# Layer-1 attention: transposed keys are copied once, then rounded and split in two halves over successive tiles; both key buffers are zeroed by the vector engine

A Trainium2 kernel in raw Bass, reviewed for correctness before it was run.

## The reference

~~~python
import numpy as np
import jax
import jax.numpy as jnp
def _softmax(x, axis=-1):
    return jax.nn.softmax(x, axis=axis)
def _gelu(x):
    return jax.nn.gelu(x, approximate=True)
def _silu(x):
    return jax.nn.silu(x)
def _sigmoid(x):
    return jax.nn.sigmoid(x)
def _layernorm(x, axis=-1, eps=1e-05):
    m = jnp.mean(x, axis=axis, keepdims=True)
    v = jnp.var(x, axis=axis, keepdims=True)
    return (x - m) / jnp.sqrt(v + eps)
def _scatter_add(tgt, idx, src, axis=0):
    return tgt.at[idx].add(src)
def _segment_sum(src, seg, n):
    return jax.ops.segment_sum(src, seg, n)
kernel_name = 'mk_prb_d2_jaxref_r4_3f01c6'
def setup_inputs(seed: int=0):
    np.random.seed(seed)
    _w = jnp.asarray
    def _L0_attn_setup():
        import jax, jax.numpy as jnp
        import numpy as np
        D_MODEL = 256
        D_QK = 256
        H = 16
        HEAD_DIM = D_QK // H
        V_DIM = D_MODEL // H
        B, S = (2, 512)
        key = jax.random.key(seed)
        ks = jax.random.split(key, 9)
        sd = 1.0 / np.sqrt(D_MODEL)
        return {'x': jax.random.normal(ks[0], (B, S, D_MODEL), dtype=jnp.float32), 'Wqk_w': jax.random.normal(ks[1], (2 * D_QK, D_MODEL), dtype=jnp.float32) * sd, 'Wqk_b': jax.random.normal(ks[2], (2 * D_QK,), dtype=jnp.float32) * 0.01, 'Wv_w': jax.random.normal(ks[3], (D_MODEL, D_MODEL), dtype=jnp.float32) * sd, 'Wv_b': jax.random.normal(ks[4], (D_MODEL,), dtype=jnp.float32) * 0.01, 'Wn_w': jax.random.normal(ks[5], (H, D_MODEL), dtype=jnp.float32) * sd, 'Wn_b': jax.random.normal(ks[6], (H,), dtype=jnp.float32) * 0.01, 'Wo_w': jax.random.normal(ks[7], (D_MODEL, D_MODEL), dtype=jnp.float32) * sd, 'Wo_b': jax.random.normal(ks[8], (D_MODEL,), dtype=jnp.float32) * 0.01}
    _L0_attn_in = _L0_attn_setup()
    def _L0_ffn_setup():
        import jax, jax.numpy as jnp
        import numpy as np
        E = 32
        K = 4
        H = 256
        I = 128
        B, S = (2, 512)
        T = B * S
        C = 256
        ROUTED_SCALE = 1.0
        def _silu_and_mul(gu):
            g, u = jnp.split(gu, 2, axis=-1)
            return jax.nn.silu(g) * u
        key = jax.random.key(seed)
        ks = jax.random.split(key, 6)
        s = 0.02
        return {'hidden_states': jax.random.normal(ks[0], (B, S, H), jnp.float32), 'gate_w': jax.random.normal(ks[1], (E, H), jnp.float32) * s, 'w_gate_up': jax.random.normal(ks[2], (E, H, 2 * I), jnp.float32) * s, 'w_down': jax.random.normal(ks[3], (E, I, H), jnp.float32) * s, 'shared_w_gate_up': jax.random.normal(ks[4], (H, 2 * I), jnp.float32) * s, 'shared_w_down': jax.random.normal(ks[5], (I, H), jnp.float32) * s}
    _L0_ffn_in = _L0_ffn_setup()
    def _L1_attn_setup():
        import jax, jax.numpy as jnp
        import numpy as np
        B, T, D = (4, 2048, 256)
        H = 16
        HD = D // H
        TOP_K = 64
        key = jax.random.key(seed)
        ks = jax.random.split(key, 6)
        x = jax.random.normal(ks[0], (B, T, D), dtype=jnp.float32)
        Wq = jax.random.normal(ks[1], (D, D), dtype=jnp.float32) * 0.02
        Wk = jax.random.normal(ks[2], (D, D), dtype=jnp.float32) * 0.02
        Wv = jax.random.normal(ks[3], (D, D), dtype=jnp.float32) * 0.02
        Wo = jax.random.normal(ks[4], (D, D), dtype=jnp.float32) * 0.02
        w_score = jax.random.normal(ks[5], (HD,), dtype=jnp.float32) * 0.02
        return {'x': x, 'Wq': Wq, 'Wk': Wk, 'Wv': Wv, 'Wo': Wo, 'w_score': w_score}
    _L1_attn_in = _L1_attn_setup()
    def _L1_ffn_setup():
        import jax, jax.numpy as jnp
        import numpy as np
        DIM = 256
        HIDDEN = 768
        SCALE = 1.0 / 127.0
        def _dequant(w_int, dtype):
            return w_int.astype(dtype) * jnp.asarray(SCALE, dtype)
        key = jax.random.key(seed)
        k_x, k_g, k_u, k_d = jax.random.split(key, 4)
        x = jax.random.normal(k_x, (4, 512, DIM), dtype=jnp.float32)
        w_gate = jax.random.randint(k_g, (HIDDEN, DIM), -127, 128, dtype=jnp.int32)
        w_up = jax.random.randint(k_u, (HIDDEN, DIM), -127, 128, dtype=jnp.int32)
        w_down = jax.random.randint(k_d, (DIM, HIDDEN), -127, 128, dtype=jnp.int32)
        return {'x': x, 'w_gate': w_gate, 'w_up': w_up, 'w_down': w_down}
    _L1_ffn_in = _L1_ffn_setup()
    _d = {'L0_attn_x': _L0_attn_in['x'], 'L0_attn_Wqk_w': _L0_attn_in['Wqk_w'], 'L0_attn_Wqk_b': _L0_attn_in['Wqk_b'], 'L0_attn_Wv_w': _L0_attn_in['Wv_w'], 'L0_attn_Wv_b': _L0_attn_in['Wv_b'], 'L0_attn_Wn_w': _L0_attn_in['Wn_w'], 'L0_attn_Wn_b': _L0_attn_in['Wn_b'], 'L0_attn_Wo_w': _L0_attn_in['Wo_w'], 'L0_attn_Wo_b': _L0_attn_in['Wo_b'], 'L0_ffn_gate_w': _L0_ffn_in['gate_w'], 'L0_ffn_w_gate_up': _L0_ffn_in['w_gate_up'], 'L0_ffn_w_down': _L0_ffn_in['w_down'], 'L0_ffn_shared_w_gate_up': _L0_ffn_in['shared_w_gate_up'], 'L0_ffn_shared_w_down': _L0_ffn_in['shared_w_down'], 'L1_attn_Wq': _L1_attn_in['Wq'], 'L1_attn_Wk': _L1_attn_in['Wk'], 'L1_attn_Wv': _L1_attn_in['Wv'], 'L1_attn_Wo': _L1_attn_in['Wo'], 'L1_attn_w_score': _L1_attn_in['w_score'], 'L1_ffn_w_gate': _L1_ffn_in['w_gate'], 'L1_ffn_w_up': _L1_ffn_in['w_up'], 'L1_ffn_w_down': _L1_ffn_in['w_down']}
    _x0 = _d['L0_attn_x']
    _d['L0_attn_x'] = jax.random.normal(jax.random.fold_in(jax.random.key(seed), 1), (8, 1024, 256), dtype=_x0.dtype)
    del _x0
    return _d
def reference(L0_attn_x, L0_attn_Wqk_w, L0_attn_Wqk_b, L0_attn_Wv_w, L0_attn_Wv_b, L0_attn_Wn_w, L0_attn_Wn_b, L0_attn_Wo_w, L0_attn_Wo_b, L0_ffn_gate_w, L0_ffn_w_gate_up, L0_ffn_w_down, L0_ffn_shared_w_gate_up, L0_ffn_shared_w_down, L1_attn_Wq, L1_attn_Wk, L1_attn_Wv, L1_attn_Wo, L1_attn_w_score, L1_ffn_w_gate, L1_ffn_w_up, L1_ffn_w_down):
    def _L0_attn_ref(x, Wqk_w, Wqk_b, Wv_w, Wv_b, Wn_w, Wn_b, Wo_w, Wo_b):
        import jax, jax.numpy as jnp
        import numpy as np
        D_MODEL = 256
        D_QK = 256
        H = 16
        HEAD_DIM = D_QK // H
        V_DIM = D_MODEL // H
        B, S = (2, 512)
        b, s, _ = x.shape
        qk = x @ Wqk_w.T + Wqk_b
        qk = qk.reshape(b, s, 2, H, HEAD_DIM)
        q, k = (qk[:, :, 0], qk[:, :, 1])
        v = (x @ Wv_w.T + Wv_b).reshape(b, s, H, V_DIM)
        n = jnp.exp(-(x @ Wn_w.T + Wn_b))
        kv = jnp.einsum('bshd,bsht->bshdt', k, v)
        kv = jnp.cumsum(kv, axis=1)
        out = jnp.einsum('bshd,bshdt->bsht', q, kv)
        out = n[..., None] * out
        out = out.reshape(b, s, D_MODEL)
        return out @ Wo_w.T + Wo_b
    def _L0_ffn_ref(hidden_states, gate_w, w_gate_up, w_down, shared_w_gate_up, shared_w_down):
        import jax, jax.numpy as jnp
        import numpy as np
        E = 32
        K = 4
        H = 256
        I = 128
        B, S = (2, 512)
        T = B * S
        C = 256
        ROUTED_SCALE = 1.0
        def _silu_and_mul(gu):
            g, u = jnp.split(gu, 2, axis=-1)
            return jax.nn.silu(g) * u
        b, s, h = hidden_states.shape
        x = hidden_states.reshape(-1, h)
        t = x.shape[0]
        logits = x @ gate_w.T
        probs = jax.nn.softmax(logits, axis=-1)
        topk_w, topk_idx = jax.lax.top_k(probs, K)
        topk_w = topk_w / jnp.sum(topk_w, axis=-1, keepdims=True)
        topk_w = topk_w * ROUTED_SCALE
        e_flat = topk_idx.reshape(-1)
        w_flat = topk_w.reshape(-1)
        t_flat = jnp.repeat(jnp.arange(t), K)
        order = jnp.argsort(e_flat)
        e_s, w_s, t_s = (e_flat[order], w_flat[order], t_flat[order])
        counts = jax.ops.segment_sum(jnp.ones_like(e_s), e_s, num_segments=E)
        starts = jnp.cumsum(counts) - counts
        pos = jnp.arange(t * K) - starts[e_s]
        slot = jnp.minimum(pos, C)
        buf = jnp.zeros((E, C + 1, h), x.dtype).at[e_s, slot].set(x[t_s])
        gu = jnp.einsum('ech,ehi->eci', buf[:, :C], w_gate_up)
        expert_out = jnp.einsum('eci,eih->ech', _silu_and_mul(gu), w_down)
        expert_out = jnp.pad(expert_out, ((0, 0), (0, 1), (0, 0)))
        gate = jnp.where(pos < C, w_s, 0.0)[:, None]
        routed = jnp.zeros_like(x).at[t_s].add(expert_out[e_s, slot] * gate)
        shared = _silu_and_mul(x @ shared_w_gate_up) @ shared_w_down
        return (routed + shared).reshape(b, s, h)
    def _L1_attn_ref(x, Wq, Wk, Wv, Wo, w_score):
        import jax, jax.numpy as jnp
        import numpy as np
        B, T, D = (4, 2048, 256)
        H = 16
        HD = D // H
        TOP_K = 64
        b, t, d = x.shape
        top_k = min(TOP_K, t)
        def proj(W):
            return jnp.einsum('btd,ed->bte', x, W).reshape(b, t, H, HD).transpose(0, 2, 1, 3)
        q = proj(Wq)
        k = proj(Wk)
        v = proj(Wv)
        idx_scores = jnp.einsum('bhtd,d->bht', k, w_score)
        _, top_idx = jax.lax.top_k(idx_scores, top_k)
        idx = top_idx[..., None]
        k_sparse = jnp.take_along_axis(k, idx, axis=2)
        v_sparse = jnp.take_along_axis(v, idx, axis=2)
        scale = HD ** (-0.5)
        scores = jnp.einsum('bhtd,bhkd->bhtk', q, k_sparse) * scale
        attn = jax.nn.softmax(scores, axis=-1)
        out = jnp.einsum('bhtk,bhkd->bhtd', attn, v_sparse)
        out = out.transpose(0, 2, 1, 3).reshape(b, t, d)
        return jnp.einsum('btd,ed->bte', out, Wo)
    def _L1_ffn_ref(x, w_gate, w_up, w_down):
        import jax, jax.numpy as jnp
        import numpy as np
        DIM = 256
        HIDDEN = 768
        SCALE = 1.0 / 127.0
        def _dequant(w_int, dtype):
            return w_int.astype(dtype) * jnp.asarray(SCALE, dtype)
        wg = _dequant(w_gate, x.dtype)
        wu = _dequant(w_up, x.dtype)
        wd = _dequant(w_down, x.dtype)
        gate = jnp.einsum('bsd,hd->bsh', x, wg)
        up = jnp.einsum('bsd,hd->bsh', x, wu)
        h = jax.nn.silu(gate) * up
        return jnp.einsum('bsh,dh->bsd', h, wd)
    x = L0_attn_x
    xn = _layernorm(x, axis=-1)
    x = x + _L0_attn_ref(xn, L0_attn_Wqk_w, L0_attn_Wqk_b, L0_attn_Wv_w, L0_attn_Wv_b, L0_attn_Wn_w, L0_attn_Wn_b, L0_attn_Wo_w, L0_attn_Wo_b) + _L0_ffn_ref(xn, L0_ffn_gate_w, L0_ffn_w_gate_up, L0_ffn_w_down, L0_ffn_shared_w_gate_up, L0_ffn_shared_w_down)
    xn = _layernorm(x, axis=-1)
    x = x + _L1_attn_ref(xn, L1_attn_Wq, L1_attn_Wk, L1_attn_Wv, L1_attn_Wo, L1_attn_w_score) + _L1_ffn_ref(xn, L1_ffn_w_gate, L1_ffn_w_up, L1_ffn_w_down)
    return x
_drawn_inputs = setup_inputs
def setup_inputs(seed=0):
    import zlib
    import numpy as np
    out = dict(_drawn_inputs(seed))
    spreads = {}
    factors = {'L0_attn_Wqk_b': 3.432,
     'L0_attn_Wv_b': 6.641,
     'L0_attn_Wn_b': 5.039,
     'L0_attn_Wo_b': 64.0,
     'L0_ffn_gate_w': 8.0,
     'L0_ffn_w_gate_up': 8.0,
     'L0_ffn_w_down': 8.0,
     'L0_ffn_shared_w_gate_up': 8.0,
     'L0_ffn_shared_w_down': 8.0,
     'L1_attn_Wq': 64.0,
     'L1_attn_Wk': 64.0,
     'L1_attn_Wv': 64.0,
     'L1_attn_Wo': 64.0,
     'L1_attn_w_score': 64.0}
    for name, (base, spread) in spreads.items():
        noise = np.random.default_rng([zlib.crc32(name.encode()), seed]).standard_normal(out[name].shape)
        drawn = base * np.exp(spread * noise) if base else spread * noise
        out[name] = jnp.asarray(drawn.astype(out[name].dtype))
    for name, factor in factors.items():
        out[name] = (out[name] * factor).astype(out[name].dtype)
    return out
~~~

## The kernel before

This version passed the check below.

Parts that the change does not touch are left out, as marked.

~~~python
from contextlib import ExitStack
import numpy as np
import concourse.bass as bass
from concourse import mybir
ALU = mybir.AluOpType
ACT = mybir.ActivationFunctionType
AX_X = mybir.AxisListType.X
F32 = mybir.dt.float32
BF16 = mybir.dt.bfloat16
F32R = mybir.dt.float32r
I32 = mybir.dt.int32
P = 128
BATCH, SEQ, D = 8, 1024, 256
TOKENS = BATCH * SEQ
NT = TOKENS // P
BT = SEQ // P
KC = D // P
H, HD = 16, 16
NE, TOPE, CAP = 32, 4, 256
EPS = 1e-5
BIG = 3.0e38
PK, PV, PQ, PN, PL, PW = 0, 256, 512, 768, 784, 816
XW = D + NE
DUMP = TOKENS
ROWS = TOKENS + P
_C = {}
# ... lines 27 to 32 left out
CW = _w
# ... lines 34 to 53 left out
class Chain:
# ... lines 55 to 60 left out
    def wait(self, k=None):
        self.eng.wait_ge(self.sem, self.base + (self.k if k is None else k))
LN_MARKS = 15
def tile_stats(dve, x_all, ln, tile0, k):
# ... lines 65 to 99 left out
def bcast(ap, axis, n):
    return ap.unsqueeze(axis).broadcast_to([*ap.shape[:axis], n, *ap.shape[axis:]])
def product_by_parts(pe, out, x_parts, w_parts, waits=()):
    passes = ((0, 0), (0, 1), (1, 0))
# ... lines 104 to 110 left out
def layer0_dense(nc, g, ins, dram):
    with ExitStack() as ctx:
        def sb(name, shape, dt=F32):
            return ctx.enter_context(nc.sbuf_tensor(name, shape, dt))
        def sem(name):
            return ctx.enter_context(nc.semaphore(name))
# ... lines 117 to 134 left out
        qbd = sb("qbd", [P, 2, KC, 8, P])
        at = sb("at", [P, 2, H, P])
        sbd = sb("sbd", [P, 2, KC, P])
        oT = sb("oT", [P, 2, KC, P])
# ... lines 139 to 269 left out
        def _(act):
            def norm(k, par, first):
                if not first:
                    act.wait_ge(t1_done, k - 1)
                    act.wait_ge(xn_stored[par], 16 * (k // 2) if isinstance(k, int) else 0)
                act.activation(xn[:, par, 0:D], x_all[:, k, :], ACT.Identity, bias=ln["nmr"][:, bass.ds(k, 1)],
                               scale=ln["rstd"][:, bass.ds(k, 1)]).then_inc(xn_done, 1)
            def put_xnT(m, par):
                act.wait_ge(t1_done, m + 1)
                turned = b_tg[:, 0:256].rearrange("p (k t) -> p k t", k=KC)
                act.copy(xnT_hi[:, par, :, :], turned)
                act.copy(xnT[:, par, :, :], turned).then_inc(xnT_done, 1)
            def put_qkT(n, par):
                act.wait_ge(t2_done, n + 1)
                act.copy(qkT[:, par, :, :], b_t2[:, :].rearrange("p (k t) -> p k t", k=4)).then_inc(qkT_done, 1)
            def exps(m, par):
                act.wait_ge(qin_done, m + 1)
# ... lines 287 to 292 left out
            def put_oT(n, par):
                act.wait_ge(o_done, n + 1)
                act.copy(oT[:, par, :, :], b_o[:, 0:256].rearrange("p (k t) -> p k t", k=KC)).then_inc(oT_done, 1)
            act.wait_ge(w_loaded, 16 * 7)
            act.copy(wproj_hi[:, :, :], wproj[:, :, :]).then_inc(w_hi_done, 1)
            act.wait_ge(ln_done, 1)
            norm(0, 0, True)
# ... lines 300 to 324 left out
        def _(dve):
            LN, KVQ, ROUTE = LN_MARKS, 0, 9
# ... lines 327 to 340 left out
            PER_TILE = 8
            def rest_of_xnT(m, par):
                dve.wait_ge(xnT_done, m + 1)
                dve.tensor_tensor(xnT_lo[:, par, :, :], xnT[:, par, :, :], xnT_hi[:, par, :, :].bitcast(F32),
                                  ALU.subtract).then_inc(xnT_lo_done, 1)
            def project(m, par):
                dve.wait_ge(kvp_done, m + 1)
# ... lines 348 to 393 left out
            def mask_scores(n, par, j):
                dve.wait_ge(a_done, 4 * n + j + 1)
                dve.tensor_tensor(at[:, par, 4 * j:4 * j + 4, :], b_a[j % 2][:, :].rearrange("p (h t) -> p h t", h=4),
                                  bcast(causal, 1, 4), ALU.mult).then_inc(am_done, 1)
            def residual(n):
# ... lines 399 to 403 left out
            dve.tensor_tensor(wproj_lo[:, :, :], wproj[:, :, :], wproj_hi[:, :, :].bitcast(F32),
                              ALU.subtract).then_inc(w_lo_done, 1)
            rest_of_xnT(0, 0)
            project(0, 0)
# ... lines 408 to 448 left out
        def _(pe):
# ... lines 450 to 497 left out
            def attend(n, par, c):
                pe.wait_ge(am_done, 4 * n + 6)
                for hf in range(KC):
                    cols = slice(hf * P, (hf + 1) * P)
                    if c > 0:
                        pe.matmul(b_o[:, cols], sbd[:, par, hf, :], qkT[:, par, hf, :], start=True, stop=False,
                                  skip_group_check=True)
                    for eo in range(2):
                        for pr in range(4):
                            last = pe.matmul(b_o[32 * pr:32 * pr + 32, cols],
                                             vz[:, par, 4 * hf + pr, 32 * eo:32 * eo + 32],
                                             at[:, par, 8 * hf + 2 * pr + eo, :], start=(c == 0 and eo == 0),
                                             stop=(eo == 1), skip_group_check=True)
                last.then_inc(o_done, 1)
# ... lines 512 to 549 left out
def expert_slots(nc, g, dram):
    with ExitStack() as ctx:
        def sb(name, shape, dt=F32):
            return ctx.enter_context(nc.sbuf_tensor(name, shape, dt))
        def sem(name):
            return ctx.enter_context(nc.semaphore(name))
# ... lines 556 to 578 left out
        table_moved = sem("table_moved")
        turned = sem("turned")
        rows_done = sem("rows_done")
        bstep = sem("bstep")
# ... lines 583 to 585 left out
        ediag = cst[:, _C["eown"][0]:_C["eown"][1]]
        slots_v = dram["slots"].rearrange("(p w) -> p w", p=P)
        slots_back = dram["slots"].rearrange("(f h e g l) -> f g e h l", f=2, h=8, e=8, g=4)
        def tiles(eng, body):
            body(0, True)
# ... lines 591 to 593 left out
        def _(dve):
# ... lines 595 to 634 left out
            dve.tensor_scalar(table[:, :, :], table[:, :, :], float(-P), None, ALU.add).then_inc(table_done, 1)
            dve.wait_ge(turned, 1)
            step.mark(dve.tensor_scalar(empty[:, :], banks[4][:, 0:2 * NE], 0.0,
                                        cst[:, _C["dump"][0]:_C["dump"][1]], ALU.is_lt, ALU.mult))
# ... lines 639 to 653 left out
        def _(pe):
# ... lines 655 to 667 left out
            pe.transpose(banks[4][:, 0:2 * NE], slots_t[:, :],
                         cst[0:2 * NE, _C["ident"][0]:_C["ident"][0] + 2 * NE]).then_inc(turned, 1)
        @block.sync
        def _(sp):
# ... lines 672 to 680 left out
EU = 8
AHEAD = 4
def routed_experts(nc, g, ins, dram):
    with ExitStack() as ctx:
        def sb(name, shape, dt=F32):
            return ctx.enter_context(nc.sbuf_tensor(name, shape, dt))
        def sem(name):
            return ctx.enter_context(nc.semaphore(name))
# ... lines 689 to 702 left out
        index_done = sem("index_done")
        turned = sem("xe_turned")
        xeT_done = sem("xeT_done")
        up_done = sem("up_done")
# ... lines 707 to 764 left out
        def _(act):
            def body(i, first, last):
                for k in range(EU):
                    e = i * EU + k
                    par = k % 2
                    act.wait_ge(turned, e + 1)
                    wait(act, up_done, e - 1)
                    act.copy(xeT[:, par, :, :], b_x[par][:, :].rearrange("p (k t) -> p k t", k=KC))\
                       .then_inc(xeT_done, 1)
                    act.wait_ge(up_done, e + 1)
# ... lines 775 to 794 left out
        def _(pe):
            def body(i, first, last):
                def turn(j, k):
# ... lines 798 to 801 left out
                    for kc in range(KC):
                        for hf in range(2):
                            op = pe.transpose(b_x[par][:, (2 * kc + hf) * P:(2 * kc + hf + 1) * P],
                                              xe[:, k, hf, kc * P:(kc + 1) * P], ident)
                    op.then_inc(turned, 1)
                def up(e, k):
                    par = k % 2
# ... lines 809 to 835 left out
ST = 4
NS = NT // ST
HID = 768
MC = HID // P
INT_SCALE = 1.0 / 127.0
TOPK = 64
NPAIR = BATCH * H // 2
def layer1_project(nc, g, ins, dram):
    with ExitStack() as ctx:
        def sb(name, shape, dt=F32):
            return ctx.enter_context(nc.sbuf_tensor(name, shape, dt))
        def sem(name):
            return ctx.enter_context(nc.semaphore(name))
# ... lines 849 to 867 left out
        xn_done = sem("xn1_done")
        turned = sem("xn1_turned")
        xst_done = sem("xst_done")
        xst_lo_done = sem("xst_lo_done")
# ... lines 872 to 892 left out
        def _(sp):
# ... lines 894 to 903 left out
            def body(b, first, last, load):
                if load:
                    load_x(b + 2)
                for c in range(BT):
# ... lines 908 to 910 left out
                    if c == 1 and not first:
                        store_score(b - 1, 1)
                    if c == ST + 1:
                        store_score(b, 0)
            body(0, True, False, True)
# ... lines 916 to 924 left out
        def _(act):
            def norm(n, par):
                wait(act, turned, n - 1)
                act.activation(xn[:, par, :], x_all[:, n, :], ACT.Identity, bias=ln["nmr"][:, bass.ds(n, 1)],
                               scale=ln["rstd"][:, bass.ds(n, 1)]).then_inc(xn_done, 1)
            def put(n, c):
                act.wait_ge(turned, n + 1)
                turned_x = b_t[c % 2][:, 0:256].rearrange("p (k t) -> p k t", k=KC)
                act.copy(xst_hi[:, c // ST, :, (c % ST) * P:(c % ST + 1) * P], turned_x).then_inc(xst_done, 1)
                act.copy(xnT[:, :, bass.ds(n * P, P)], turned_x).then_inc(kept, 1)
            def put_score(b, s):
                act.wait_ge(idx_done, 2 * b + s + 1)
                wait(act, score_stored[s], 16 * b)
                act.copy(score[:, s, :], b_i[s][0:H, :]).then_inc(score_done, 1)
            act.wait_ge(w_loaded, 32)
            act.copy(wkv_hi[:, :, :], wkv[:, :, :]).then_inc(w_hi_done, 1)
            act.wait_ge(ln_done, 1)
            norm(0, 0)
            norm(1, 1)
            put(0, 0)
            def body(b, first, last):
                for c in range(BT):
                    n = b * BT + c
                    if c == 0 and not first:
                        put_score(b - 1, 1)
                    if c == ST:
                        put_score(b, 0)
                    if c == BT - 2 and not last:
# ... lines 953 to 960 left out
        def _(dve):
# ... lines 962 to 966 left out
            dve.tensor_tensor(wkv_lo[:, :, :], wkv[:, :, :], wkv_hi[:, :, :].bitcast(F32),
                              ALU.subtract).then_inc(w_lo_done, 1)
            step.mark(dve.tensor_tensor(wprod[:, :, :].rearrange("p k (h e) -> p k h e", e=HD),
                                        wkv[:, :, 0:D].rearrange("p k (h e) -> p k h e", e=HD),
# ... lines 971 to 977 left out
            dve.tensor_tensor(widx_lo[:, :, :], widx[:, :, :], widx_hi[:, :, :].bitcast(F32),
                              ALU.subtract).then_inc(widx_done, 1)
            fixed = step.k
            def rest_of_x(n, c):
                dve.wait_ge(kept, n + 1)
                cols = slice((c % ST) * P, (c % ST + 1) * P)
                dve.tensor_tensor(xst_lo[:, c // ST, :, cols], xnT[:, :, bass.ds(n * P, P)],
                                  xst_hi[:, c // ST, :, cols].bitcast(F32), ALU.subtract).then_inc(xst_lo_done, 1)
            rest_of_x(0, 0)
            def body(b, first, last):
# ... lines 988 to 1006 left out
        def _(pe):
            def turn(n, c):
                pe.wait_ge(xn_done, n + 1)
                wait(pe, kept, n - 1)
                for k in range(KC):
                    op = pe.transpose(b_t[c % 2][:, k * P:(k + 1) * P], xn[:, c % 2, k * P:(k + 1) * P], ident)
                op.then_inc(turned, 1)
            def project(n, c):
                pe.wait_ge(xst_done, n + 1)
                wait(pe, kv_done, n - 3)
                cols = slice((c % ST) * P, (c % ST + 1) * P)
                product_by_parts(pe, b_kv[c % 4][:, :],
                                 [lambda k, p=p: p[:, c // ST, k, cols] for p in (xst_hi, xst_lo)],
                                 [lambda k, p=p: p[:, k, :] for p in (wkv_hi, wkv_lo)],
                                 (None, None, lambda: pe.wait_ge(xst_lo_done, n + 1))).then_inc(kvp_done, 1)
            def key_scores(b, s):
                pe.wait_ge(xst_lo_done, b * BT + (s + 1) * ST)
                wait(pe, score_done, 2 * b + s - 1)
                product_by_parts(pe, b_i[s][0:H, :], [lambda k, p=p: p[:, k, :] for p in (widx_hi, widx_lo)],
# ... lines 1026 to 1028 left out
            def body(b, first, last):
                for c in range(BT):
                    n = b * BT + c
                    if c == 0 and not first:
                        key_scores(b - 1, 1)
                    if c == ST:
                        if first:
                            pe.wait_ge(widx_done, 1)
# ... lines 1037 to 1042 left out
def layer1_ffn_and_keys(nc, g, ins, dram):
    with ExitStack() as ctx:
        def sb(name, shape, dt=F32):
            return ctx.enter_context(nc.sbuf_tensor(name, shape, dt))
        def sem(name):
            return ctx.enter_context(nc.semaphore(name))
# ... lines 1049 to 1112 left out
        def _(act):
            def round_x(t, par):
                act.copy(x_hi[:, par, :, :], xnT[:, :, bass.ds(t * 512, 512)]).then_inc(x_hi_done, 1)
            def whole_to_float(w, src, k, loaded):
                act.wait_ge(loaded, 16)
                act.copy(w[:, :, :], src.rearrange("p (k n) -> p k n", k=k)).then_inc(weights_done, 1)
            round_x(0, 0)
            whole_to_float(wg, scores_int, KC, wg_loaded)
            whole_to_float(wu, keys_int, KC, wu_loaded)
            def body(i, first, last):
                for s in range(2):
                    for m in range(MC):
# ... lines 1125 to 1133 left out
                        wait(act, down_done, 2 * (j - 2))
                        act.copy(h_hi[:, (s * MC + m) % 3, :], h[:, par, :]).then_inc(h_hi_done, 1)
                        if m == 1 and not (last and s == 1):
                            round_x(2 * i + s + 1, (s + 1) % 2)
            supertiles(act, body)
        @block.vector
        def _(dve):
            step = Chain(dve, estep)
            def rest_of_x(t, par):
                dve.wait_ge(x_hi_done, t + 1)
                dve.tensor_tensor(x_lo[:, par, :, :], xnT[:, :, bass.ds(t * 512, 512)],
                                  x_hi[:, par, :, :].bitcast(F32), ALU.subtract).then_inc(x_lo_done, 1)
            def choose_keys(r):
                src, dst = scores[:, r % 2, :], scores[:, (r + 1) % 2, :]
                if r == 0:
                    dve.wait_ge(scores_loaded, 16)
                else:
                    step.wait()
                step.mark(dve.max(best[:, r % 2, :], src))
# ... lines 1153 to 1168 left out
            def add(t, par, hf):
                dve.wait_ge(down_done, 2 * ((t + 1) * MC - 1) + hf + 1)
                rows = x_all[:, bass.ds(t * ST + 2 * hf, 2), :]
                dve.scalar_tensor_tensor(out=rows, in0=b_y[par][hf][:, :].rearrange("p (c n) -> p c n", c=2),
                                         scalar=INT_SCALE * INT_SCALE, in1=rows, op0=ALU.mult,
                                         op1=ALU.add).then_inc(x_done, 1)
            rest_of_x(0, 0)
            def body(i, first, last):
                for s in range(2):
                    for m in range(MC):
# ... lines 1179 to 1188 left out
                        dve.tensor_tensor(h_lo[:, third, :], h[:, par, :], h_hi[:, third, :].bitcast(F32),
                                          ALU.subtract).then_inc(h_lo_done, 1)
                        if first and j < TOPK // 8:
                            choose_keys(j)
# ... lines 1193 to 1232 left out
                        if first and s == 0 and m == 2:
                            pe.wait_ge(weights_done, 3)
                        if first and s == 1 and m == MC - 1:
                            pe.wait_ge(x_done, 2)
                            pe.wait_ge(key_row_done, 1)
                            pe.transpose(b_y[0][0][:, 0:P], key_row[:, :], ident).then_inc(key_turned, 1)
                        if not first and s == 0 and m == 2:
                            pe.wait_ge(key_rows_done, 2)
                        if m >= 2:
                            down(2 * i + s, s, m - 2)
                        elif not (first and s == 0):
                            down(2 * i + s - 1, (s + 1) % 2, m + MC - 2)
            supertiles(pe, body)
            for m in (MC - 2, MC - 1):
                down(NS - 1, 1, m)
KEY_PLACES = [(64 * j + 32 * pp, 64 * (1 - j) + 32 * pp, (j, slice(pp * P, (pp + 1) * P))) for j in range(2)
              for pp in range(2)]
def layer1_attention(nc, g, ins, out):
    with ExitStack() as ctx:
        def sb(name, shape, dt=F32):
            return ctx.enter_context(nc.sbuf_tensor(name, shape, dt))
        def sem(name):
            return ctx.enter_context(nc.semaphore(name))
        cst, x_all, xnT, keys = g["cst"], g["x_all"], g["xnT_all"], g["keys"]
        wq = sb("wq1_sb", [P, KC, D])
        wo = sb("wo1_sb", [P, KC, D])
        kz = sb("kz", [P, KC, 4, 32])
        kT = sb("kT1", [P, KC, P])
        kbd = sb("kbd", [P, 2, 4, 2, 2 * P], F32R)
        zero = sb("zero", [P, 1])
        vb = sb("vb", [P, 2, 8, 34])
        q_parts = sb("q_parts", [P, 2, 4, 512], F32R)
        smax = sb("smax", [P, 2, H])
        s_sb = sb("s_sb", [P, 2, H, TOPK])
        p_sb = sb("p_sb", [P, 2, H, TOPK])
        pT = sb("pT", [P, 2, 8, P])
        rden = sb("rden", [P, 2, H])
        att = sb("att", [P, 2, D])
        attT = sb("attT", [P, 2, KC, P])
        b_s, b_p, b_q, b_o, b_w = g["banks"][0:2], g["banks"][2:4], g["banks"][4], g["banks"][5], g["banks"][6]
        b_k = g["banks"][7]
        w_loaded = sem("w2_loaded")
        zero_done = sem("zero_done")
        kz_done = sem("kz_done")
        k_turned = sem("k_turned")
        kT_done = sem("kT_done")
        k_hi_done = sem("k_hi_done")
        q_hi_done = sem("q_hi_done")
        kbd_zero = [sem("kbd_zero0"), sem("kbd_zero1")]
        kbd_done = sem("kbd_done")
        vb_done = sem("vb_done")
        qp_done = sem("q1p_done")
        qT_done = sem("q1T_done")
        s_done = sem("s1_done")
        sub_done = sem("sub_done")
        exp_done = sem("exp_done")
        p_turned = sem("p_turned")
        pT_done = sem("pT_done")
        av_done = sem("av_done")
        att_done = sem("att_done")
        att_turned = sem("att_turned")
        attT_done = sem("attT_done")
        wo_done = sem("wo_done")
        out_done = sem("out_done")
# ... lines 1297 to 1321 left out
        def _(pool):
            pool.memset(zero[:, :], 0.0)
            pool.memset(vb[:, :, :, :], 0.0).then_inc(zero_done, 1)
            pool.wait_ge(zero_done, 1)
# ... lines 1326 to 1328 left out
            def body(i, first, last):
                for par in range(2):
                    b = 2 * i + par
                    kv = keys[:, bass.ds(b * 8, 8), :]
                    wait(pool, k_turned, b)
                    k_in = kv[:, :, 0:16].rearrange("p (k a) e -> p k a e", k=KC)
                    pool.tensor_tensor(kz[:, :, :, 0:16], k_in, low.unsqueeze(2).unsqueeze(3).broadcast_to(k_in.shape),
                                       ALU.mult)
                    pool.tensor_tensor(kz[:, :, :, 16:32], k_in,
                                       high.unsqueeze(2).unsqueeze(3).broadcast_to(k_in.shape),
                                       ALU.mult).then_inc(kz_done, 1)
                    wait(pool, av_done, (b - 1) * BT)
                    v_in = kv[:, :, 16:32]
                    pool.tensor_tensor(vb[:, par, :, 0:16], v_in, low.unsqueeze(2).broadcast_to(v_in.shape), ALU.mult)
                    pool.tensor_tensor(vb[:, par, :, 17:33], v_in, high.unsqueeze(2).broadcast_to(v_in.shape), ALU.mult)\
                        .then_inc(vb_done, 1)
                    if first and par == 0:
                        pool.tensor_copy(kbd[:, 1, :, :, :].rearrange("p a b c -> p (a b c)"),
                                         zero[:, :].broadcast_to([P, 16 * P])).then_inc(kbd_zero[1], 1)
            pairs_of_batches(pool, body)
        @block.scalar
        def _(act):
            def put_kT(b, par):
                act.wait_ge(k_turned, b + 1)
                wait(act, kbd_done, b)
                turned = b_k[:, 0:256].rearrange("p (k t) -> p k t", k=KC)
                if isinstance(b, int) and b < 2:
                    act.wait_ge(kbd_zero[b], 1)
                wait(act, s_done, 2 * BT * (b - 1))
                for at, twin, slots in KEY_PLACES:
                    act.copy(kbd[at:at + 32, par, slots[0]:4:2, 0, slots[1]], turned[at:at + 32, :, :])
                    act.copy(kbd[twin:twin + 32, par, slots[0]:4:2, 0, slots[1]], turned[at:at + 32, :, :])
                act.copy(kT[:, :, :], turned).then_inc(kT_done, 1)
            def put_q(q, par, k):
                act.wait_ge(qp_done, 2 * q + k + 1)
                act.activation(q_parts[0:64, par, 2 * k, :], b_q[0:64, :], ACT.Copy, scale=HD ** -0.5)
                act.activation(q_parts[64:P, par, 2 * k + 1, :], b_q[64:P, :], ACT.Copy,
                               scale=HD ** -0.5).then_inc(q_hi_done, 1)
            def exps(n, par):
                act.wait_ge(sub_done, 2 * n + 2)
                wait(act, p_turned, 2 * (n - 1))
                act.activation(p_sb[:, par, :, :], s_sb[:, par, :, :], ACT.Exp).then_inc(exp_done, 1)
            def put_pT(n, par):
                for hf in range(2):
                    act.wait_ge(p_turned, 2 * n + hf + 1)
                    wait(act, av_done, n - 1)
                    act.copy(pT[:, par, 4 * hf:4 * hf + 4, :], b_p[hf][:, :].rearrange("p (a t) -> p a t", a=4))\
                       .then_inc(pT_done, 1)
            def put_attT(n, par):
                act.wait_ge(att_turned, n + 1)
                wait(act, wo_done, n - 1)
                act.copy(attT[:, par, :, :], b_k[:, 256:512].rearrange("p (k t) -> p k t", k=KC))\
                   .then_inc(attT_done, 1)
            put_kT(0, 0)
            for k in range(KC):
                put_q(0, 0, k)
            exps(0, 0)
            def body(i, first, last):
                for c in range(2 * BT):
                    n = i * (2 * BT) + c
                    if c % BT == ST and not (last and c == BT + ST):
                        put_kT(2 * i + c // BT + 1, (c // BT + 1) % 2)
                    if c % ST < KC and not (last and c >= 2 * BT - ST):
                        put_q(4 * i + c // ST + 1, (c // ST + 1) % 2, c % ST)
                    put_pT(n, c % 2)
                    if not (last and c == 2 * BT - 1):
                        exps(n + 1, (c + 1) % 2)
                    if not (first and c < 2):
                        put_attT(n - 2, c % 2)
            pairs_of_batches(act, body)
            put_attT(NT - 2, 0)
            put_attT(NT - 1, 1)
        @block.vector
        def _(dve):
            dve.wait_ge(zero_done, 1)
            dve.tensor_copy(kbd[:, 0, :, :, :].rearrange("p a b c -> p (a b c)"),
                            zero[:, :].broadcast_to([P, 16 * P])).then_inc(kbd_zero[0], 1)
            def spread_keys(b, par):
                dve.wait_ge(kT_done, b + 1)
                for at, twin, slots in KEY_PLACES:
                    rounded = kbd[at:at + 32, par, slots[0]:4:2, 0, slots[1]].bitcast(F32)
                    for to in (at, twin):
                        op = dve.tensor_tensor(kbd[to:to + 32, par, slots[0]:4:2, 1, slots[1]], kT[at:at + 32, :, :],
                                               rounded, ALU.subtract)
                op.then_inc(kbd_done, 1)
            def rest_of_q(q, par, k):
                dve.wait_ge(q_hi_done, 2 * q + k + 1)
                for j, (at, twin) in enumerate(((0, 64), (64, 0))):
                    slot = 2 * k + j
                    op = dve.scalar_tensor_tensor(out=q_parts[twin:twin + 64, par, slot, :], in0=b_q[at:at + 64, :],
                                                  scalar=HD ** -0.5, in1=q_parts[at:at + 64, par, slot, :].bitcast(F32),
                                                  op0=ALU.mult, op1=ALU.subtract)
                op.then_inc(qT_done, 1)
            def subtract_max(n, par, k):
                heads = slice(8 * k, 8 * k + 8)
                sc = b_s[k][:, :].rearrange("p (h j) -> p h j", j=TOPK)
                step = Chain(dve, fstep, 2 * n + k)
                dve.wait_ge(s_done, 2 * n + k + 1)
                step.mark(dve.tensor_reduce(smax[:, par, heads], sc, AX_X, ALU.max))
                step.wait()
                wait(dve, exp_done, n - 1)
                dve.tensor_tensor(s_sb[:, par, heads, :], sc, bcast(smax[:, par, heads], 2, TOPK),
                                  ALU.subtract).then_inc(sub_done, 1)
            def normalise(n, par):
                dve.wait_ge(av_done, n + 1)
                wait(dve, att_turned, n - 1)
                o = b_o[:, 0:272].rearrange("p (a x e) -> p a x e", a=8, x=2)
                dve.reciprocal(rden[:, par, :].rearrange("p (a x) -> p a x", x=2), o[:, :, :, 16]).then_inc(rec_done, 1)
                dve.wait_ge(rec_done, n + 1)
                dve.tensor_tensor(att[:, par, :].rearrange("p (a x e) -> p a x e", a=8, x=2), o[:, :, :, 0:16],
                                  bcast(rden[:, par, :].rearrange("p (a x) -> p a x", x=2), 3, 16),
                                  ALU.mult).then_inc(att_done, 1)
            def residual(n):
                dve.wait_ge(wo_done, n + 1)
                dve.tensor_tensor(x_all[:, n, :], x_all[:, n, :], b_w[:, 0:256], ALU.add).then_inc(out_done, 1)
            for k in range(KC):
                rest_of_q(0, 0, k)
            spread_keys(0, 0)
            for k in range(2):
                subtract_max(0, 0, k)
            def body(i, first, last):
                for c in range(2 * BT):
                    n = i * (2 * BT) + c
                    if c % BT == ST and not (last and c == BT + ST):
                        spread_keys(2 * i + c // BT + 1, (c // BT + 1) % 2)
                    if not (last and c == 2 * BT - 1):
                        for k in range(2):
                            subtract_max(n + 1, (c + 1) % 2, k)
                    if c % ST < KC and not (last and c >= 2 * BT - ST):
                        rest_of_q(4 * i + c // ST + 1, (c // ST + 1) % 2, c % ST)
                    if not (first and c == 0):
                        normalise(n - 1, (c + 1) % 2)
                    if not (first and c < 3):
                        residual(n - 3)
            pairs_of_batches(dve, body)
            normalise(NT - 1, 1)
            for n in range(NT - 3, NT):
                residual(n)
        @block.tensor
        def _(pe):
            def turn_keys(b):
                pe.wait_ge(kz_done, b + 1)
                wait(pe, kT_done, b)
                for k in range(KC):
                    op = pe.transpose(b_k[:, k * P:(k + 1) * P], kz[:, k, :, :], ident)
                op.then_inc(k_turned, 1)
            def project_q(q, k):
# ... lines 1476 to 1480 left out
            def scores(n, c, bpar, q):
                if c % ST == 0:
                    pe.wait_ge(qT_done, 2 * q + 2)
                for k in range(KC):
                    wait(pe, sub_done, 2 * (n - 1) + k + 1)
                    for slot in (2 * k, 2 * k + 1):
                        for part in range(2):
                            op = pe.matmul(b_s[k][:, (slot % 2) * 256:(slot % 2 + 1) * 256],
                                           q_parts[:, c // ST % 2, slot, (c % ST) * P:(c % ST + 1) * P],
                                           kbd[:, bpar, slot, part, :], start=(part == 0), stop=(part == 1))
                    op.then_inc(s_done, 1)
            def turn_p(n, par):
# ... lines 1493 to 1507 left out
            def turn_att(n, par):
                pe.wait_ge(att_done, n + 1)
                wait(pe, attT_done, n)
                for k in range(KC):
                    op = pe.transpose(b_k[:, 256 + k * P:256 + (k + 1) * P], att[:, par, k * P:(k + 1) * P], ident)
                op.then_inc(att_turned, 1)
            def output(n, par):
                pe.wait_ge(attT_done, n + 1)
                wait(pe, out_done, n)
                for k in range(KC):
                    op = pe.matmul(b_w[:, 0:256], attT[:, par, k, :], wo[:, k, :], start=(k == 0), stop=(k == KC - 1))
                op.then_inc(wo_done, 1)
            pe.wait_ge(w_loaded, 32)
            turn_keys(0)
            for k in range(KC):
                project_q(0, k)
            pe.wait_ge(kbd_done, 1)
            scores(0, 0, 0, 0)
            def body(i, first, last):
                for c in range(2 * BT):
                    n = i * (2 * BT) + c
                    if c % BT == ST and not (last and c == BT + ST):
                        pe.wait_ge(attT_done, n - 2)
                        turn_keys(2 * i + c // BT + 1)
                    if c % ST < KC and not (last and c >= 2 * BT - ST):
                        project_q(4 * i + c // ST + 1, c % ST)
                    if not (last and c == 2 * BT - 1):
                        d = (c + 1) % (2 * BT)
                        if d % BT == 0:
                            pe.wait_ge(kbd_done, 2 * i + (c + 1) // BT + 1)
                        scores(n + 1, d, d // BT, 4 * i + (c + 1) // ST)
                    turn_p(n, c % 2)
                    if not (first and c == 0):
                        attend(n - 1, (c + 1) % 2, (c + 2 * BT - 1) % (2 * BT) // BT)
                    if c % BT == 0:
                        pe.wait_ge(vb_done, 2 * i + c // BT + 1)
                    if not (first and c < 3):
                        output(n - 3, (c + 1) % 2)
                    if c % BT == ST and not (last and c == BT + ST):
                        pe.wait_ge(kT_done, 2 * i + c // BT + 2)
                    if not (first and c < 2):
                        turn_att(n - 2, c % 2)
            pairs_of_batches(pe, body)
            attend(NT - 1, 1, 1)
            output(NT - 3, 1)
# ... lines 1553 to 1556 left out
def layers(nc, ins, out):
    with ExitStack() as ctx:
        def sb(name, shape, dt=F32):
            return ctx.enter_context(nc.sbuf_tensor(name, shape, dt))
        g = {"cst": sb("csts", [P, CW]), "x_all": sb("x_all", [P, NT, D]),
# ... lines 1562 to 1564 left out
             "banks": [ctx.enter_context(nc.psum_tensor(f"bank{i}", [P, 512], F32)) for i in range(8)]}
        dram = {"xrows": nc.dram_tensor("xrows", (ROWS, XW), F32).ap(),
                "x1": nc.dram_tensor("x1_sum", (ROWS, D), F32).ap(),
                "slots": nc.dram_tensor("slot_table", (NE * CAP,), F32).ap(),
                "kvrows": nc.dram_tensor("kvrows", (TOKENS * H, 2 * HD), F32).ap(),
                "scores": nc.dram_tensor("key_scores", (BATCH * H, SEQ), F32).ap()}
        with ExitStack() as c0:
            g["place"] = c0.enter_context(nc.sbuf_tensor("place", [P, NT, NE], F32))
            g["slot_rows"] = c0.enter_context(nc.sbuf_tensor("slot_rows", [P, 2 * NE], I32))
# ... lines 1574 to 1581 left out
def kernel(**inputs):
# ... lines 1583 to 1588 left out
    arrays = {
# ... lines 1590 to 1592 left out
        "bproj": np.tile(np.concatenate(biases), (P, 1)),
        "wo": a["L0_attn_Wo_w"].T,
        "bo": np.tile(a["L0_attn_Wo_b"], (P, 1)),
# ... lines 1596 to 1600 left out
        "wsc": np.tile(a["L1_attn_w_score"], (P, 1)),
# ... lines 1602 to 1609 left out
    for name, v in arrays.items():
        v = np.ascontiguousarray(v)
        feed["in_" + name] = v
        ins[name] = nc.dram_tensor("in_" + name, v.shape, mybir.dt.from_np(v.dtype), kind="ExternalInput").ap()
    out = nc.dram_tensor("out", (BATCH, SEQ, D), F32, kind="ExternalOutput").ap()
# ... lines 1615 to 1618 left out
~~~

## The change

The scalar engine should empty the key transpose from PSUM with a single copy into `kT`, so that the bank is freed early. The rounded F32R copies in `kbd` are then made from `kT` in SBUF, one half (`j`) per tile, and the vector engine forms the remainders one tile later. This spreads the key work of each batch over three tiles, where before it sat in a single one. Both `kbd` buffers are now zeroed by the vector engine at the start, which takes that work off GpSimd and leaves one `kbd_zero` semaphore.

~~~diff
--- before.py
+++ after.py
@@ -1244,10 +1244,10 @@
                             down(2 * i + s - 1, (s + 1) % 2, m + MC - 2)
             supertiles(pe, body)
             for m in (MC - 2, MC - 1):
                 down(NS - 1, 1, m)
-KEY_PLACES = [(64 * j + 32 * pp, 64 * (1 - j) + 32 * pp, (j, slice(pp * P, (pp + 1) * P))) for j in range(2)
-              for pp in range(2)]
+KEY_PLACES = [[(64 * j + 32 * pp, 64 * (1 - j) + 32 * pp, slice(j, 4, 2), slice(pp * P, (pp + 1) * P))
+               for pp in range(2)] for j in range(2)]
 def layer1_attention(nc, g, ins, out):
     with ExitStack() as ctx:
         def sb(name, shape, dt=F32):
             return ctx.enter_context(nc.sbuf_tensor(name, shape, dt))
@@ -1277,9 +1277,9 @@
         k_turned = sem("k_turned")
         kT_done = sem("kT_done")
         k_hi_done = sem("k_hi_done")
         q_hi_done = sem("q_hi_done")
-        kbd_zero = [sem("kbd_zero0"), sem("kbd_zero1")]
+        kbd_zero = sem("kbd_zero")
         kbd_done = sem("kbd_done")
         vb_done = sem("vb_done")
         qp_done = sem("q1p_done")
         qT_done = sem("q1T_done")
@@ -1341,25 +1341,26 @@
                     v_in = kv[:, :, 16:32]
                     pool.tensor_tensor(vb[:, par, :, 0:16], v_in, low.unsqueeze(2).broadcast_to(v_in.shape), ALU.mult)
                     pool.tensor_tensor(vb[:, par, :, 17:33], v_in, high.unsqueeze(2).broadcast_to(v_in.shape), ALU.mult)\
                         .then_inc(vb_done, 1)
-                    if first and par == 0:
-                        pool.tensor_copy(kbd[:, 1, :, :, :].rearrange("p a b c -> p (a b c)"),
-                                         zero[:, :].broadcast_to([P, 16 * P])).then_inc(kbd_zero[1], 1)
             pairs_of_batches(pool, body)
         @block.scalar
         def _(act):
-            def put_kT(b, par):
+            def put_kT(b):
                 act.wait_ge(k_turned, b + 1)
-                wait(act, kbd_done, b)
-                turned = b_k[:, 0:256].rearrange("p (k t) -> p k t", k=KC)
-                if isinstance(b, int) and b < 2:
-                    act.wait_ge(kbd_zero[b], 1)
+                wait(act, kbd_done, 2 * b)
+                act.copy(kT[:, :, :], b_k[:, 0:256].rearrange("p (k t) -> p k t", k=KC)).then_inc(kT_done, 1)
+            def round_keys(b, par, j):
+                if isinstance(b, int) and b == 0:
+                    act.wait_ge(kT_done, 1)
+                    act.wait_ge(kbd_zero, 2)
+                else:
+                    act.wait_ge(kT_done, b + 1)
                 wait(act, s_done, 2 * BT * (b - 1))
-                for at, twin, slots in KEY_PLACES:
-                    act.copy(kbd[at:at + 32, par, slots[0]:4:2, 0, slots[1]], turned[at:at + 32, :, :])
-                    act.copy(kbd[twin:twin + 32, par, slots[0]:4:2, 0, slots[1]], turned[at:at + 32, :, :])
-                act.copy(kT[:, :, :], turned).then_inc(kT_done, 1)
+                for at, twin, slots, cols in KEY_PLACES[j]:
+                    for to in (at, twin):
+                        op = act.copy(kbd[to:to + 32, par, slots, 0, cols], kT[at:at + 32, :, :])
+                op.then_inc(k_hi_done, 1)
             def put_q(q, par, k):
                 act.wait_ge(qp_done, 2 * q + k + 1)
                 act.activation(q_parts[0:64, par, 2 * k, :], b_q[0:64, :], ACT.Copy, scale=HD ** -0.5)
                 act.activation(q_parts[64:P, par, 2 * k + 1, :], b_q[64:P, :], ACT.Copy,
@@ -1378,39 +1379,44 @@
                 act.wait_ge(att_turned, n + 1)
                 wait(act, wo_done, n - 1)
                 act.copy(attT[:, par, :, :], b_k[:, 256:512].rearrange("p (k t) -> p k t", k=KC))\
                    .then_inc(attT_done, 1)
-            put_kT(0, 0)
+            put_kT(0)
+            for j in range(2):
+                round_keys(0, 0, j)
             for k in range(KC):
                 put_q(0, 0, k)
             exps(0, 0)
             def body(i, first, last):
                 for c in range(2 * BT):
                     n = i * (2 * BT) + c
                     if c % BT == ST and not (last and c == BT + ST):
-                        put_kT(2 * i + c // BT + 1, (c // BT + 1) % 2)
+                        put_kT(2 * i + c // BT + 1)
                     if c % ST < KC and not (last and c >= 2 * BT - ST):
                         put_q(4 * i + c // ST + 1, (c // ST + 1) % 2, c % ST)
                     put_pT(n, c % 2)
                     if not (last and c == 2 * BT - 1):
                         exps(n + 1, (c + 1) % 2)
                     if not (first and c < 2):
                         put_attT(n - 2, c % 2)
+                    if ST <= c % BT < ST + 2 and not (last and c >= BT):
+                        round_keys(2 * i + c // BT + 1, (c // BT + 1) % 2, c % BT - ST)
             pairs_of_batches(act, body)
             put_attT(NT - 2, 0)
             put_attT(NT - 1, 1)
         @block.vector
         def _(dve):
             dve.wait_ge(zero_done, 1)
-            dve.tensor_copy(kbd[:, 0, :, :, :].rearrange("p a b c -> p (a b c)"),
-                            zero[:, :].broadcast_to([P, 16 * P])).then_inc(kbd_zero[0], 1)
-            def spread_keys(b, par):
-                dve.wait_ge(kT_done, b + 1)
-                for at, twin, slots in KEY_PLACES:
-                    rounded = kbd[at:at + 32, par, slots[0]:4:2, 0, slots[1]].bitcast(F32)
+            for par in range(2):
+                dve.tensor_copy(kbd[:, par, :, :, :].rearrange("p a b c -> p (a b c)"),
+                                zero[:, :].broadcast_to([P, 16 * P])).then_inc(kbd_zero, 1)
+            def rest_of_keys(b, par, j):
+                dve.wait_ge(k_hi_done, 2 * b + j + 1)
+                for at, twin, slots, cols in KEY_PLACES[j]:
+                    rounded = kbd[at:at + 32, par, slots, 0, cols].bitcast(F32)
                     for to in (at, twin):
-                        op = dve.tensor_tensor(kbd[to:to + 32, par, slots[0]:4:2, 1, slots[1]], kT[at:at + 32, :, :],
-                                               rounded, ALU.subtract)
+                        op = dve.tensor_tensor(kbd[to:to + 32, par, slots, 1, cols], kT[at:at + 32, :, :], rounded,
+                                               ALU.subtract)
                 op.then_inc(kbd_done, 1)
             def rest_of_q(q, par, k):
                 dve.wait_ge(q_hi_done, 2 * q + k + 1)
                 for j, (at, twin) in enumerate(((0, 64), (64, 0))):
@@ -1442,21 +1448,22 @@
                 dve.wait_ge(wo_done, n + 1)
                 dve.tensor_tensor(x_all[:, n, :], x_all[:, n, :], b_w[:, 0:256], ALU.add).then_inc(out_done, 1)
             for k in range(KC):
                 rest_of_q(0, 0, k)
-            spread_keys(0, 0)
+            for j in range(2):
+                rest_of_keys(0, 0, j)
             for k in range(2):
                 subtract_max(0, 0, k)
             def body(i, first, last):
                 for c in range(2 * BT):
                     n = i * (2 * BT) + c
-                    if c % BT == ST and not (last and c == BT + ST):
-                        spread_keys(2 * i + c // BT + 1, (c // BT + 1) % 2)
                     if not (last and c == 2 * BT - 1):
                         for k in range(2):
                             subtract_max(n + 1, (c + 1) % 2, k)
                     if c % ST < KC and not (last and c >= 2 * BT - ST):
                         rest_of_q(4 * i + c // ST + 1, (c // ST + 1) % 2, c % ST)
+                    if ST + 1 <= c % BT < ST + 3 and not (last and c >= BT):
+                        rest_of_keys(2 * i + c // BT + 1, (c // BT + 1) % 2, c % BT - ST - 1)
                     if not (first and c == 0):
                         normalise(n - 1, (c + 1) % 2)
                     if not (first and c < 3):
                         residual(n - 3)
@@ -1520,9 +1527,9 @@
             pe.wait_ge(w_loaded, 32)
             turn_keys(0)
             for k in range(KC):
                 project_q(0, k)
-            pe.wait_ge(kbd_done, 1)
+            pe.wait_ge(kbd_done, 2)
             scores(0, 0, 0, 0)
             def body(i, first, last):
                 for c in range(2 * BT):
                     n = i * (2 * BT) + c
@@ -1533,9 +1540,9 @@
                         project_q(4 * i + c // ST + 1, c % ST)
                     if not (last and c == 2 * BT - 1):
                         d = (c + 1) % (2 * BT)
                         if d % BT == 0:
-                            pe.wait_ge(kbd_done, 2 * i + (c + 1) // BT + 1)
+                            pe.wait_ge(kbd_done, 4 * i + 2 * ((c + 1) // BT) + 2)
                         scores(n + 1, d, d // BT, 4 * i + (c + 1) // ST)
                     turn_p(n, c % 2)
                     if not (first and c == 0):
                         attend(n - 1, (c + 1) % 2, (c + 2 * BT - 1) % (2 * BT) // BT)
~~~

## The check

The check is the build for the chip, then a run in the instruction-level simulator with its race detector on. The run must end, and the outputs must be finite and agree with the reference within bounds. The ways it can end:

A. it passes
B. a data race: two accesses to the same memory (SBUF, PSUM or DRAM) that nothing orders, a PSUM bank conflict among them
C. a semaphore race: a wait that different increments can meet, or an increment or clear that is not ordered with a wait and can change what the wait sees
D. deadlock or hang: instructions wait on each other for ever, whether the build finds the cycle, the simulator stops, or the run times out
E. NaN or inf turns up in an output or on the way
F. wrong values: finite, but they differ from the reference by more than the check allows
G. a read of memory that was never written or still holds another tile's data, or an access out of bounds
H. the build refuses the kernel: no space, an operand or instruction that the hardware rules do not allow, or a check of the builder such as low-precision accumulation
I. the chip stops the program with an error

## The review, before the run

The change is confined to `layer1_attention`. It concerns `kT`, `kbd`, the bank `b_k` and the semaphores `kT_done`, `k_hi_done`, `kbd_done` and `kbd_zero`.

**Counts.** `k_hi_done` is raised only by ACT and `kbd_done` only by DVE, each twice per batch. That is 2 in the prologue plus 14 for batches 1 to 7, so 16 in all.
- DVE waits `2 * b + j + 1`, at most 16.
- PE waits 2 before batch 0. At c=7 it waits `4 * i + 2 * ((c + 1) // BT) + 2` = 4i+4, which is both halves of batch 2i+1. At c=15 it waits 4i+6, which is batch 2i+2. At i=3, c=7 the value is 16, which is reached.
- ACT waits `kbd_done` at `2 * b` in `put_kT(b)`, which is both halves of batch b-1.
- `kbd_zero` gets two increments, both from DVE, and has one waiter at 2.

No semaphore has two engines incrementing it.

**Trip guards.** ACT rounds at c%8 = 4 and 5, and DVE takes the remainders at 5 and 6. Both use the guard `not (last and c >= BT)`, which agrees with `put_kT`'s `c == BT + ST`. The parity `(c // BT + 1) % 2` is 1 for b=2i+1 and 0 for b=2i+2, matching `bpar`.

**`kT`.** It is a single buffer. The read by ACT itself follows `wait_ge(kT_done, b + 1)`. It is rewritten only after `kbd_done` reaches 2b. DVE passes that count after `k_hi_done`, so ACT's own reads in `round_keys(b-1)` are covered too.

**`kbd` part 0.** `round_keys(b)` overwrites what scores of batch b-2 read. `s_done` at `2 * BT * (b - 1)` is exactly the last score of batch b-2. DVE's older reads of it precede PE's `kbd_done` wait.

**`kbd` part 1.** DVE writes it after `k_hi_done`, so it inherits the same `s_done` wait. While DVE handles j=0, ACT may be writing j=1. Those are slots 1 and 3 against slots 0 and 2, so the bytes are disjoint. The strided extents interleave, but existing code already has such interleaving: `put` writes `xnT[:, :, ds(n*P, P)]` while `rest_of_x` may read another n.

**Zeros.** Batch 1 no longer waits for its zeros. However, `round_keys(0, 0, 0)` waits `kbd_zero` for 2 and ACT runs in order. DVE's own overwrite of its zeros is ordered through ACT's `k_hi_done`. The size 4·2·256 = 2048 equals `16 * P`.

**PSUM `b_k`.** ACT now reads the key half once, and that copy raises `kT_done`. PE still waits for it before `turn_att` writes the other half, and waits `attT_done` at n-2 before `turn_keys`. In the prologue, the `kbd_done` wait implies `kT_done`.

**Deadlock.** In the prologue, `rest_of_q` on DVE precedes `rest_of_keys`, and ACT issues `round_keys` before `put_q`. `round_keys` needs only `kT_done` and `kbd_zero`, so the chain starts.

In the body, DVE at c=5 needs ACT's end of c=4. That needs `put_attT(n-2)`, hence PE's `turn_att(n-2)` at c=4, hence `normalise(n-2)` at DVE's c=3. DVE at c=6 needs ACT's end of c=5, by the same argument. PE needs the result only at c=7. Every edge points to earlier work.

**Operands and numerics.** `slice(j, 4, 2)` has two elements, so the shapes are [32, 2, 128] on both sides. Start partitions are 0, 32, 64 and 96. The two SBUF inputs of the subtraction start at the same `at`, so they share a quadrant, as the Trainium skill's VectorE page advises. The fp32 copy followed by F32R rounding gives the same split as rounding straight from PSUM.

**Least trust:** the `kbd` overlap at c=5, where ACT rounds j=1 while DVE subtracts j=0. It is closed by the disjoint slots.

Chances: A 0.93, B 0.025, C 0.01, D 0.015, E 0.003, F 0.007, G 0.003, H 0.005, I 0.002.

Forecast: A

## The result

The version passed the check.

## Which parts matter

Each of these was run through the same check:

- the change without its part at lines 1459 to 1537 (from `if not (first and c == 0):`) of the kernel before: failed with a data race ("RaceCondition: Single-core race (core 0) / READ(kbd) without proper synchronization with prior op WRITE(kbd) which is DVE instruction #2736, but this READ is only synchronized with DVE instructions through #2735. / Prior Instruction I-10733 : DVE TensorTensor wait:S[k_hi_done]>=2 out=[dt.float32r@kbd_set+262912:[[4096, 32], [1024, 2], [1, 128]]] in=[dt.float32@kT1_set+16384:[[256, 32], [1, 256]], dt.float32@kbd_set+262656:[[4096, 32], [1024, 2], [1, 128]]] op=AluOpType.subtract ")

## Why

**PE's first wait.** The split into halves means DVE raises `kbd_done` twice per batch. PE must therefore wait for 2 before batch 0: `pe.wait_ge(kbd_done, 2)`.

The partial run removes three things: the body call of `rest_of_keys`, this new wait and the new body wait. It fails with a data race on `kbd`. The prior write carries `wait:S[k_hi_done]>=2`, which is `2 * b + j + 1` for b=0, j=1. Its output offset 262912 is 64·4096 + 768, which is partition 64, slot 1, part 1 of the buffer at `par` 0. That makes it the first subtraction of `rest_of_keys(0, 0, 1)`.

The read is "only synchronized with DVE instructions through #2735", the instruction just before it and hence the last of j=0. The message does not name the reader's engine. In the code shown, only `scores` on PE reads part 1. With a wait of 1, PE was ordered behind slots 0 and 2 and not behind slots 1 and 3.

**PE's later waits.** `4 * i + 2 * ((c + 1) // BT) + 2` gives 4 at i=0, c=7, where batch 1 begins, and 6 at c=15. The old formula gives 2 at c=7, which batch 0 has already met, so batch 1's scores would be unordered with the second half of its remainders, which DVE issues at c=6 behind the `subtract_max` that those scores wait on; the first half, at c=5, stands ahead of that `subtract_max` (not run alone). The partial run reported the prologue race first and does not test this wait.

**Order inside a trip.** On DVE, `subtract_max(n + 1, ...)` stands ahead of `rest_of_keys`, which starts at c%8=5. On ACT, `exps(n+1)` stands ahead of `round_keys`, which starts at c%8=4.

Suppose `rest_of_keys` had taken the old place of `spread_keys`, at the head of trip c%8=4. DVE would wait there for `k_hi_done`, with `subtract_max(n + 1, ...)` behind it. ACT would wait in `exps(n+1)` for `sub_done`, with `round_keys` behind it. Each would hold what the other needs, a deadlock (not run).

**`kT`, one buffer.** `wait(act, kbd_done, 2 * b)` holds the rewrite until both halves of batch b-1 are subtracted. PE gives a second path by reading: `turn_keys(b)` follows PE's own `kbd_done` wait for batch b-1, and ACT waits on `k_turned`.

**`kbd` reuse.** Each batch raises `s_done` 16 times. `2 * BT * (b - 1)` is 16(b-1), the end of batch b-2, which last used the same parity. DVE's writes to part 1 follow through `k_hi_done`.

**Zeros.** Both fills are now on DVE and both raise `kbd_zero`. ACT waits for 2 before its first rounding, and later ones follow in ACT's program order. DVE's writes over its zeros come after `k_hi_done`.

**Two halves in flight.** ACT may round j=1 while DVE subtracts j=0. `slice(j, 4, 2)` gives slots 1, 3 against 0, 2, so no byte is shared.

**PSUM.** The only read of the key half of `b_k` is now the copy that raises `kT_done`, and PE waits on that before `turn_att`.

The full pass shows that these orders together satisfy the check, and the partial run shows that its removed part is needed. No run shows which of the other waits could be dropped. The bodies of `wait` and `pairs_of_batches` are left out above, so their handling of the first trips rests on the pass.

## On a chip

The Trainium skill's VectorE page describes a chip hang after an instruction whose two SBUF inputs start in different quadrants; in the code, the new subtractions start both inputs at the same `at`, so they are not of that kind. Nothing shown settles how a chip rounds the F32R copies, or whether spreading the key work over three tiles gains time.

## The review in hindsight

The forecast was right. The deciding step was the count: two `kbd_done` increments per batch set against "PE waits 2 before batch 0" and 4i+4 and 4i+6 later. The partial run, which restores the old PE waits among other things, fails exactly at the second half of batch 0.

The deadlock paragraph has a gap. It follows ACT's end of trip c=4 through `put_attT(n-2)` only. `exps(n+1)` also stands ahead of `round_keys` in that trip and waits on DVE's `subtract_max(n+1)`. That is the tighter edge, and it is safe because `rest_of_keys` comes a trip later and stands behind `subtract_max`.

The `xnT` comparison for interleaved extents is an analogy; the disjoint slots carry that argument by themselves.

## What to carry to other kernels

When one signalled step is split into several, recompute every wait on its semaphore: the first wait before a loop as well as the formula inside it. Here a partial version that kept PE's old waits (and lacked the body's `rest_of_keys` call) raced, before batch 0, on the half that the smaller count does not cover. When reading a race report, decode the printed wait value and offsets to learn which half was left unordered.
